# A change to a kernel

A Trainium2 kernel in raw Bass. Each change is traced through the code before it is run; then its result is given, and at the end why.

## The inputs

From the reference program:

~~~python
kernel_name = 'mk_xattn_seq_d2_seqx_r4_8b6be6'
~~~

The reference program's inputs, by name, type and shape:

~~~text
x: float32 [2, 512, 512]
ctx_1024: float32 [2, 1024, 256]
pos_1xS: int32 [1, 512]
mask_BxS_ik0: int32 [2, 512]
L0_xattn_ln_in_w: float32 [512]
L0_xattn_ln_post_attn_w: float32 [512]
L0_xattn_ln_post_cross_w: float32 [512]
L0_xattn_v_qkv: float32 [512, 1536]
L0_xattn_l_qkv: float32 [512, 1536]
L0_xattn_v_dense: float32 [512, 512]
L0_xattn_l_dense: float32 [512, 512]
L0_xattn_cq_w: float32 [512, 256]
L0_xattn_ckv_w: float32 [256, 512]
L0_xattn_cdense_w: float32 [256, 512]
L0_xattn_v_gate: float32 [512, 1376]
L0_xattn_v_up: float32 [512, 1376]
L0_xattn_v_down: float32 [1376, 512]
L0_xattn_l_gate: float32 [512, 1376]
L0_xattn_l_up: float32 [512, 1376]
L0_xattn_l_down: float32 [1376, 512]
L1_xattn_W_mem: float32 [512, 256]
L1_xattn_W_gate: float32 [512, 1024]
L1_xattn_b_gate: float32 [512]
L1_xattn_norm_w: float32 [512]
~~~

## The kernel

This version passes the check below. Parts that the changes do not touch are left out, as marked.

~~~python
import numpy as np
import concourse.bass as bass
from concourse import mybir
from contextlib import ExitStack
F32 = mybir.dt.float32
F32R = mybir.dt.float32r
BF16 = mybir.dt.bfloat16
I32 = mybir.dt.int32
U32 = mybir.dt.uint32
ALU = mybir.AluOpType
ACT = mybir.ActivationFunctionType
AX = mybir.AxisListType.X
P = 128
B, L, H = 2, 512, 512
T = B * L // P
TB = L // P
KH = H // P
NH = 16
HD = H // NH
C = 256
KC = C // P
CHD = C // NH
M = 1024
MT = M // P
F = 1376
EPS = 1e-6
NEG = -1e30
PAIRS = NH // 2
UNITS = B * PAIRS
SLOTS = 4
ONES = 96
FS = [384, 384, 384, 224]
NORMS = ["in", "cross", "mlp"]
TURNS = [(s, t) for s in NORMS for t in range(T)]
turn_no = {k: i for i, k in enumerate(TURNS)}
SMALL = 16 * (3 + B)
def rotary_table():
    inv = (1.0 / np.float32(10000.0) ** (np.arange(0, HD, 2, dtype=np.float32) / np.float32(HD))).astype(np.float32)
    a = np.outer(np.arange(L, dtype=np.float32), inv).astype(np.float32)
    return np.concatenate([np.cos(a), np.sin(a), -np.sin(a)], axis=1).astype(np.float32)
def raw32(ap):
    return ap.bitcast(F32)
def attention_steps(per_unit):
# ... lines 44 to 69 left out
def xattn_kernel(nc, x, ctx_in, pos, tt, ln_in_w, ln_attn_w, ln_cross_w, v_qkv, l_qkv, v_dense, l_dense,
                 cq_w, ckv_w, cdense_w, v_gate, v_up, v_down, l_gate, l_up, l_down,
                 W_mem, W_gate, b_gate, norm_w, out):
    x_d = x.rearrange("b l h -> (b l) h")
    ctx_d = ctx_in.rearrange("b m c -> (b m) c")
    out_d = out.rearrange("b l h -> (b l) h")
    table = nc.inline_tensor(rotary_table(), name="rotary_table")
    table_d = table.ap() if hasattr(table, "ap") else table
    qkv_w, dense_w = [l_qkv, v_qkv], [l_dense, v_dense]
    gate_w, up_w, down_w = [l_gate, v_gate], [l_up, v_up], [l_down, v_down]
    def scratch(name, shape, dt=F32):
        return nc.dram_tensor(name, shape, dt, kind="Internal").ap()
    q_scr = scratch("q_scr", [2, H, B * L])
    k_scr = scratch("k_scr", [2, H, B * L])
    v_scr = scratch("v_scr", [B * L, NH * 64], F32)
    cq_scr = scratch("cq_scr", [2, C, B * L])
    ck_scr = scratch("ck_scr", [2, C, B * M])
    cv_scr = scratch("cv_scr", [B * M, NH * 32], F32)
    ctxT_scr = scratch("ctxT_scr", [2, P, KC, B * M])
    ctx = ExitStack()
    with ctx:
        def sem(name):
            return ctx.enter_context(nc.semaphore(name))
        base = (nc.sbuf_base + 31) // 32 * 32
        place = [base]
        def sb_at(name, shape, dt, offset):
            return nc.alloc_sbuf_tensor_at(name, shape, dt, offset=offset)
        def keep(name, shape, dt):
            words = int(np.prod(shape[1:])) * (2 if dt == BF16 else 4)
            t = sb_at(name, shape, dt, place[0])
            place[0] += (words + 31) // 32 * 32
            return t
        def area(size):
            at = place[0]
            place[0] += size
            return at
        hs = keep("hs", [P, T, H], F32)
        actT_hi = keep("actT_hi", [P, KH, B * L], F32R)
        actT_lo = keep("actT_lo", [P, KH, B * L], F32R)
        ident = keep("ident", [P, P], F32)
# ... lines 110 to 112 left out
        w_row = keep("w_row", [P, H], F32)
        rot = keep("rot", [P, TB, 3 * HD // 2], F32)
        pos_i = keep("pos_i", [P, TB], I32)
# ... lines 116 to 131 left out
        KB = 1024
# ... lines 133 to 144 left out
        ctxT_hi = sb_at("ctxT_hi", [P, KC, B * M], F32R, base + 16 * KB)
        ctxT_lo = sb_at("ctxT_lo", [P, KC, B * M], F32R, base + 32 * KB)
# ... lines 147 to 188 left out
        def mem_at(name, shape, dt, cursor=mem):
            t = sb_at(name, shape, dt, cursor[0])
            cursor[0] += int(np.prod(shape[1:])) * 4
            return t
        mcT_hi = mem_at("mcT_hi", [P, KC, B * M], F32R)
        mcT_lo = mem_at("mcT_lo", [P, KC, B * M], F32R)
        mc_hi = mem_at("mc_hi", [P, MT, C], F32R)
        mc_lo = mem_at("mc_lo", [P, MT, C], F32R)
        mc_raw = mem_at("mc_raw", [P, MT, C], F32)
# ... lines 198 to 212 left out
        def ps(name, shape):
            return ctx.enter_context(nc.psum_tensor(name, shape, F32))
        banks = [ps("work0", [P, H]), ps("work1", [P, H]), ps("pair0", [P, 2, H]), ps("pair1", [P, 2, H]),
                 ps("acc0", [P, H]), ps("acc1", [P, H])]
        W0, W1, PR0, PR1, A0, A1 = range(6)
# ... lines 218 to 220 left out
        filled_as = {}
        def claim(pe, product, place_):
            n = fills[place_]
            fills[place_] += 1
            assert product not in filled_as, product
            filled_as[product] = (place_, n)
            if n:
                pe.wait_ge(bank_freed[place_], n)
            return banks[place_]
        def fill_done(mm, product):
            mm.then_inc(bank_filled[filled_as[product][0]], 1)
        def wait_filled(eng, product):
            place_, n = filled_as[product]
            eng.wait_ge(bank_filled[place_], n + 1)
            return banks[place_]
        def free(ins, product):
            ins.then_inc(bank_freed[filled_as[product][0]], 1)
        def wait_emptied(eng, product):
            place_, n = filled_as[product]
            eng.wait_ge(bank_freed[place_], n + 1)
        consts_ready = sem("consts_ready")
        rot_ready = sem("rot_ready")
        small_in = sem("small_in")
        masks_ready = sem("masks_ready")
        w_row_in = sem("w_row_in")
        ctx_in_s = [sem(f"ctx_in{i}") for i in range(4)]
        x_in = [sem(f"x_in{t}") for t in range(T)]
        raw_in = [sem(f"raw_in{i}") for i in range(2)]
        weights_ready = [sem(f"weights_ready{i}") for i in range(2)]
        high_copied = [sem(f"high_copied{i}") for i in range(2)]
        small_w_in = sem("small_w_in")
        small_w_ready = sem("small_w_ready")
        hi_done = sem("hi_done")
        stage_out = [sem(f"stage_out{i}") for i in range(2)]
        v_out = [sem(f"v_out{i}") for i in range(2)]
        ctxT_out = sem("ctxT_out")
        squares_done = sem("squares_done")
        rstd_done = sem("rstd_done")
        xs_done = sem("xs_done")
        by_sin_done = sem("by_sin_done")
        rotated = sem("rotated")
        stack_in = [sem(f"stack_in{i}") for i in range(SLOTS)]
# ... lines 263 to 268 left out
        stack_set = sem("stack_set")
        silu_done = sem("silu_done")
        hid_done = sem("hid_done")
        pool_chain = sem("pool_chain")
        dve_chain = sem("dve_chain")
        lmem_in = sem("lmem_in")
        mcT_in = sem("mcT_in")
        nmax_done = sem("nmax_done")
        exp_done = sem("exp_done")
        gate_in = sem("gate_in")
        gate_done = sem("gate_done")
        wm_hi_done = sem("wm_hi_done")
        wm_ready = sem("wm_ready")
        mc_in = sem("mc_in")
        mc_hi_done = sem("mc_hi_done")
        mc_ready = sem("mc_ready")
# ... lines 285 to 295 left out
        QKV = ("v", "k", "q")
        CQ_STEPS = [(b + 1) * TB + 2 for b in range(B)]
# ... lines 298 to 307 left out
        def weight_pieces(cut):
            s = cut_at[cut][0]
            if cut == "ckv":
                return [(ckv_hi[:, :, :], ckv_lo[:, :, :], ckv_raw[:, :, :])]
            if isinstance(cut, str):
                return [(qkv_hi[s][:, e, :, :], qkv_lo[s][:, e, :, :], qkv_raw[s][:, e, :, :]) for e in range(2)]
            fw = FS[cut[1]]
            a = KH * 2 * fw
            ends = [(P, 0, a // 2), (P, a // 2, a), (P, a, a + fw // P * H)]
            if fw % P:
                ends.append((fw % P, a + fw // P * H, a + (fw // P + 1) * H))
            return [(ff_hi[s][0:n, c0:c1], ff_lo[s][0:n, c0:c1], ff_raw[s][0:n, c0:c1]) for n, c0, c1 in ends]
# ... lines 320 to 328 left out
        def wait_weights(eng, cut):
            eng.wait_ge(weights_ready[cut_at[cut][0]], split_count[cut])
        self_steps = attention_steps(TB)
        cross_steps = attention_steps(MT)
        def three(pe, acc, stat, mov, first, last):
            s_hi, s_lo = stat
            m_hi, m_lo = mov
            pe.matmul(acc, s_hi, m_hi, start=first, stop=False)
            pe.matmul(acc, s_hi, m_lo, start=False, stop=False)
            return pe.matmul(acc, s_lo, m_hi, start=False, stop=last)
        def both(hi, lo, *key):
            return hi[key], lo[key]
        block = ctx.enter_context(nc.Block())
        @block.tensor
        def _(pe):
# ... lines 344 to 351 left out
            for n in range(B * M // L):
                for u in range(4 * n + 2, 4 * n + 4):
                    wait_emptied(pe, ("ctxT", u))
                for m in range(KC):
                    acc = claim(pe, ("kT", n, m), (A0, A1)[m])
# ... lines 357 to 366 left out
            def turn_act(stage, t):
                pe.wait_ge(xs_done, turn_no[(stage, t)] + 1)
                acc = claim(pe, ("actT", stage, t), t % 2)
                for k in range(KH):
                    mm = pe.transpose(acc[:, k * P:(k + 1) * P], xs[:, t % 2, k * P:(k + 1) * P], ident[:, :])
                fill_done(mm, ("actT", stage, t))
            for t in range(T):
                turn_act("in", t)
            def turn_rotated(c, t):
                pe.wait_ge(rotated, {"k": 0, "q": T}[c] + t + 1)
                acc = claim(pe, ("rotT", c, t), t % 2)
                for k in range(KH):
                    mm = pe.transpose(acc[:, k * P:(k + 1) * P], by_cos[:, t % 2, k * P:(k + 1) * P], ident[:, :])
                fill_done(mm, ("rotT", c, t))
# ... lines 381 to 397 left out
            def work_bank():
                work[0] += 1
                return work[0] % 2
# ... lines 401 to 489 left out
            for n in range(T + 3):
                if n < T:
                    wait_emptied(pe, ("self", "ctxT", n // TB, n % TB))
                    for e in range(2):
                        acc = claim(pe, ("dense", n, e), (A0, A1)[e])
# ... lines 495 to 513 left out
            for n in range(T + 2):
                if n < T:
                    wait_emptied(pe, ("cross", "ctxT", n // TB, n % TB))
                    acc = claim(pe, ("cdense", n), (A0, A1)[n % 2])
                    for k in range(KC):
# ... lines 519 to 581 left out
            for m in range(KC):
                acc = claim(pe, ("G", m), (A0, A1)[m])
                for k in range(KH):
                    mm = three(pe, acc[:, :], both(wm_hi, wm_lo, slice(None), k, slice(m * P, (m + 1) * P)),
                               both(wgT_hi, wgT_lo, slice(None), KH + k, slice(None)), k == 0, k == KH - 1)
                fill_done(mm, ("G", m))
            for b in range(B):
                for t in range((b + 1) * TB - 2, (b + 1) * TB):
                    wait_emptied(pe, ("hsT", t))
                for m in range(KC):
                    acc = claim(pe, ("qm", b, m), (PR0, PR1)[m])
                    for k in range(KH):
                        mm = three(pe, acc[:, 0, :], both(wm_hi, wm_lo, slice(None), k, slice(m * P, (m + 1) * P)),
                                   both(actT_hi, actT_lo, slice(None), k, slice(b * L, (b + 1) * L)), k == 0, k == KH - 1)
                    fill_done(mm, ("qm", b, m))
            pe.wait_ge(mcT_in, 32)
            for n in range(T + 2):
                if n < T:
                    b = n // TB
                    if n % TB == 0:
                        for m in range(KC):
                            wait_emptied(pe, ("qm", b, m))
                    acc = claim(pe, ("ms", n), (PR0, PR1)[n % 2])
                    for h in range(M // L):
                        c0 = b * M + h * L
                        for k in range(KC):
                            mm = three(pe, acc[:, h, :], both(qm_hi, qm_lo, slice(None), k, slice(n * P, (n + 1) * P)),
                                       both(mcT_hi, mcT_lo, slice(None), k, slice(c0, c0 + L)), k == 0, k == KC - 1)
                    fill_done(mm, ("ms", n))
                if n >= 2:
                    pe.wait_ge(am_done, n - 1)
                    acc = claim(pe, ("amT", n - 2), W0)
                    for k in range(KC):
                        mm = pe.transpose(acc[:, k * P:(k + 1) * P], am[:, k * P:(k + 1) * P], ident[:, :])
                    fill_done(mm, ("amT", n - 2))
                if 1 <= n <= T:
                    t = n - 1
# ... lines 619 to 641 left out
                if 1 <= n <= T:
                    t = n - 1
                    acc = claim(pe, ("gate", t), A1)
                    for k in range(KH):
                        three(pe, acc[:, :], both(actT_hi, actT_lo, slice(None), k, slice(t * P, (t + 1) * P)),
                              both(wgT_hi, wgT_lo, slice(None), k, slice(None)), k == 0, False)
                    pe.wait_ge(mc_ready, t // TB + 1)
                    acc = claim(pe, ("am", t), A0)
                    for m in range(MT):
                        if m % 4 == 0:
                            wait_emptied(pe, ("attnT", t, m // 4))
                        mm = three(pe, acc[:, 0:C], both(attnT_hi, attnT_lo, slice(None), m, slice(None)),
                                   both(mc_hi, mc_lo, slice(None), m, slice(None)), m == 0, m == MT - 1)
                    fill_done(mm, ("am", t))
        @block.scalar
        def _(act):
            def hi_part(product, dst, src_of):
                acc = wait_filled(act, product)
                hi_no[product] = len(hi_no) + 1
                act.activation(dst, src_of(acc), ACT.Copy).then_inc(hi_done, 1)
            def tiles(acc, n=KH):
                return acc[:, 0:n * P].rearrange("p (k t) -> p k t", k=n)
            def staged_hi(product, src_of=lambda a: a[:, :]):
                z = stage_no[product]
                if z >= 2:
                    act.wait_ge(stage_out[z % 2], 32 * (z // 2))
                hi_part(product, stage_hi[:, z % 2, :], src_of)
            def squares(stage, t, product):
                if product is None:
                    act.wait_ge(x_in[t], 16)
                else:
                    wait_emptied(act, product)
                before = NORMS.index(stage) * T + t
                if before:
                    act.wait_ge(squares_done, before)
                act.activation(square_out[:, :], hs[:, t, :], ACT.Square,
                               accum_out=sum_sq[:, NORMS.index(stage), t:t + 1]).then_inc(squares_done, 1)
            def act_hi(product, t, n=KH):
                hi_part(product, actT_hi[:, 0:n, t * P:(t + 1) * P], lambda a: tiles(a, n))
            def copy_high(cut, i=None):
                s = cut_at[cut][0]
                for hi, lo, raw in weight_pieces(cut)[slice(None) if i is None else slice(i, i + 1)]:
                    act.activation(hi, raw, ACT.Copy).then_inc(high_copied[s], 1)
            act.wait_ge(raw_in[1], 16)
            copy_high("ckv")
            for u in range(B * MT):
                hi_part(("ctxT", u), ctxT_hi[:, :, u * P:(u + 1) * P], lambda a: tiles(a, KC))
                if u % 2:
                    squares("in", u // 2, None)
            for n in range(B * M // L):
                for m in range(KC):
                    staged_hi(("kT", n, m))
            act.wait_ge(raw_in[0], 32)
            copy_high("v")
            act.wait_ge(consts_ready, 2)
            for u in range(B * MT):
                acc = wait_filled(act, ("cv", u))
                if u >= 2:
                    act.wait_ge(v_out[u % 2], 16 * (u // 2))
                free(act.activation(cv_tile[:, u % 2, :, 0:CHD], acc[:, 0, 0:C].rearrange("p (h d) -> p h d", h=NH),
                                    ACT.Copy), ("cv", u))
            act.wait_ge(ctxT_out, 32)
            for t in range(T):
                act_hi(("actT", "in", t), t)
            wait_filled(act, ("cv", B * MT - 1))
            act.wait_ge(raw_in[1], 16 + 32)
            copy_high("k")
            for c in ("k", "q"):
                for t in range(T):
                    staged_hi(("rotT", c, t))
                    if c == "k" and t == 0:
# ... lines 713 to 715 left out
            def attend(kind, steps, per_unit, uses_before):
                causal = kind == "self"
                scale = 1.0 / np.sqrt(HD if causal else CHD)
                for todo in steps:
                    for what, u, r in todo:
                        slot = u % SLOTS
                        if what == "max_rows":
# ... lines 723 to 735 left out
                            for part in range(2):
                                act.dma_start(raw32(q_st[slot][ONES + part:ONES + part + 1, :, :]),
                                              raw32(stage_hi[2 * part:2 * part + 2, v % 2, :])).then_inc(rows_in[slot], 16)
                        elif what == "probs":
                            n = u * per_unit + r
# ... lines 741 to 814 left out
            for m in range(KC):
                hi_part(("G", m), G_hi[:, m, :], lambda a: a[:, :])
            for m in range(KC):
                wait_filled(act, ("G", m))
            for b in range(B):
                for m in range(KC):
                    hi_part(("qm", b, m), qm_hi[:, m, b * L:(b + 1) * L], lambda a: a[:, 0, :])
            def context_hi(b):
                act.wait_ge(mc_in, 16 * (b + 1))
                if b:
                    wait_filled(act, ("am", b * TB - 1))
                act.activation(mc_hi[:, :, :], mc_raw[:, :, :], ACT.Copy).then_inc(mc_hi_done, 1)
            context_hi(0)
            for n in range(T + 2):
                if n >= 2:
                    hi_part(("amT", n - 2), amT_hi[:, :, :], lambda a: tiles(a, KC))
                if 1 <= n <= T:
                    for h in range(2):
                        hi_part(("attnT", n - 1, h), attnT_hi[:, 4 * h:4 * h + 4, :], lambda a: tiles(a, 4))
                if n < T:
                    acc = wait_filled(act, ("ms", n))
# ... lines 836 to 843 left out
                    act.wait_ge(gate_in, t + 1)
                    act.activation(stage1[:, :], stage0[:, :], ACT.Tanh, scale=0.5).then_inc(gate_done, 1)
                    act.wait_ge(fused_done, t + 1)
                    act.wait_ge(squares_done, 3 * T + t)
                    act.activation(square_out[:, :], xs[:, t % 2, :], ACT.Square,
                                   accum_out=sum_sq[:, 3, t:t + 1]).then_inc(squares_done, 1)
                if n == TB:
                    context_hi(1)
        @block.vector
        def _(dve):
            chain = [0]
            def link(ins):
                chain[0] += 1
                ins.then_inc(dve_chain, 1)
                dve.wait_ge(dve_chain, chain[0])
            def tiles(acc, n=KH):
                return acc[:, 0:n * P].rearrange("p (k t) -> p k t", k=n)
            def lo_part(product, dst, hi, src_of):
                dve.wait_ge(hi_done, hi_no[product])
                acc = banks[filled_as[product][0]]
                free(dve.tensor_tensor(dst, src_of(acc), hi.bitcast(F32), ALU.subtract), product)
            def staged_lo(product, src_of=lambda a: a[:, :]):
                z = stage_no[product]
                lo_part(product, stage_lo[:, z % 2, :], stage_hi[:, z % 2, :], src_of)
            def act_lo(product, t, n=KH):
                cols = slice(t * P, (t + 1) * P)
                lo_part(product, actT_lo[:, 0:n, cols], actT_hi[:, 0:n, cols], lambda a: tiles(a, n))
            def normed(stage, t):
                no = turn_no[(stage, t)]
                dve.wait_ge(rstd_done, no + 1)
                if no >= 2:
                    wait_filled(dve, ("actT", *TURNS[no - 2]))
                dve.scalar_tensor_tensor(out=xs[:, t % 2, :], in0=hs[:, t, :],
                                         scalar=rstd[:, NORMS.index(stage), t:t + 1], in1=w_row[:, :],
                                         op0=ALU.mult, op1=ALU.mult).then_inc(xs_done, 1)
            dve.wait_ge(small_in, SMALL)
            link(dve.tensor_scalar(eq_tmp[:, :], tt_next[:, :], 1.0, None, ALU.is_equal))
            link(dve.tensor_scalar(is_l[:, :], tt_now[:, :], 1.0, None, ALU.is_equal))
            link(dve.tensor_tensor(is_v[:, :], is_l[:, :], eq_tmp[:, :], ALU.mult))
            link(dve.tensor_scalar(is_l[:, :], is_v[:, :], -1.0, 1.0, ALU.mult, ALU.add))
            masks = [is_l, is_v]
            for u in range(B * MT):
                lo_part(("ctxT", u), ctxT_lo[:, :, u * P:(u + 1) * P], ctxT_hi[:, :, u * P:(u + 1) * P],
                        lambda a: tiles(a, KC))
            for n in range(B * M // L):
                for m in range(KC):
                    staged_lo(("kT", n, m))
            dve.wait_ge(w_row_in, 16)
            for t in range(T):
                normed("in", t)
                if t >= 1:
                    act_lo(("actT", "in", t - 1), t - 1)
            act_lo(("actT", "in", T - 1), T - 1)
            dve.wait_ge(rot_ready, 16 * TB)
            wait_filled(dve, ("cv", B * MT - 1))
            for v in range(2):
                dve.wait_ge(v_out[v], 16 * MT)
            done_mix = 0
            for ci, c in enumerate(QKV):
                for t in range(T):
                    for e in range(2):
                        acc = wait_filled(dve, ("qkv", c, t, e))
                        if c == "v":
                            if e == 0 and t >= 2:
                                dve.wait_ge(v_out[t % 2], 16 * (MT + t // 2))
                            if e == 0 and t < 2:
                                dve.wait_ge(consts_ready, 3)
# ... lines 911 to 940 left out
            def attend(kind, steps, per_unit):
                causal = kind == "self"
                before = 0 if causal else UNITS
                for todo in steps:
                    for what, u, r in todo:
# ... lines 946 to 986 left out
                        elif what == "turn_back":
                            acc = wait_filled(dve, (kind, "PVT", u))
                            pair = u % PAIRS
                            if u == PAIRS:
                                for i in range(TB):
                                    wait_filled(dve, (kind, "ctxT", 0, i))
                            if causal:
                                v4 = acc[:, :].rearrange("p (i j d) -> p i j d", i=TB, j=2)
# ... lines 995 to 1016 left out
            attend("self", self_steps, TB)
            dve.wait_ge(w_row_in, 32)
            for n in range(T + 3):
                if n < T:
# ... lines 1021 to 1034 left out
            attend("cross", cross_steps, MT)
            dve.wait_ge(w_row_in, 48)
            for n in range(T + 2):
                if n < T:
# ... lines 1039 to 1081 left out
            for g in range(KC + 2 * KH):
                hi, lo = (wmT_hi[:, g, :], wmT_lo[:, g, :]) if g < KC else (wgT_hi[:, g - KC, :], wgT_lo[:, g - KC, :])
                lo_part(("wT", g), lo, hi, lambda a: a[:, :])
            dve.wait_ge(wm_hi_done, 1)
            dve.tensor_tensor(wm_lo[:, :, :], wm_raw[:, :, :], wm_hi[:, :, :].bitcast(F32), ALU.subtract).then_inc(wm_ready, 1)
            for t in range(T):
                act_lo(("hsT", t), t)
            for m in range(KC):
                lo_part(("G", m), G_lo[:, m, :], G_hi[:, m, :], lambda a: a[:, :])
            for b in range(B):
                for m in range(KC):
                    cols = slice(b * L, (b + 1) * L)
                    lo_part(("qm", b, m), qm_lo[:, m, cols], qm_hi[:, m, cols], lambda a: a[:, 0, :])
            def context_lo(b):
                dve.wait_ge(mc_hi_done, b + 1)
                dve.tensor_tensor(mc_lo[:, :, :], mc_raw[:, :, :], mc_hi[:, :, :].bitcast(F32), ALU.subtract).then_inc(mc_ready, 1)
            context_lo(0)
            dve.wait_ge(w_row_in, 80)
            for n in range(T + 3):
                if 2 <= n < T + 2:
                    lo_part(("amT", n - 2), amT_lo[:, :, :], amT_hi[:, :, :], lambda a: tiles(a, KC))
                if n < T:
                    acc = wait_filled(dve, ("ms", n))
# ... lines 1105 to 1108 left out
                if 1 <= n <= T:
                    for h in range(2):
                        lo_part(("attnT", n - 1, h), attnT_lo[:, 4 * h:4 * h + 4, :], attnT_hi[:, 4 * h:4 * h + 4, :],
                                lambda a: tiles(a, 4))
                if n >= 3:
                    t = n - 3
                    dve.wait_ge(rstd_done, 3 * T + t + 1)
                    dve.scalar_tensor_tensor(out=xs[:, t % 2, :], in0=xs[:, t % 2, :], scalar=rstd[:, 3, t:t + 1],
                                             in1=w_row[:, :], op0=ALU.mult, op1=ALU.mult).then_inc(row_done, 1)
                if 2 <= n < T + 2:
                    t = n - 2
# ... lines 1120 to 1134 left out
                    dve.scalar_tensor_tensor(out=xs[:, t % 2, :], in0=stage0[:, :], scalar=0.5,
                                             in1=hs[:, t, :], op0=ALU.mult, op1=ALU.add).then_inc(fused_done, 1)
                if n < T:
                    dve.wait_ge(exp_done, n + 1)
# ... lines 1139 to 1143 left out
                    if t >= 1:
                        wait_filled(dve, ("amT", t - 1))
                    ins = dve.tensor_scalar(am[:, :], acc[:, 0:C], inv_den[:, t % 2, 0, 0:1], None, ALU.mult)
                    free(ins, ("am", t))
                    wait_emptied(dve, ("am", t))
                    dve.sem_inc(am_done, 1)
                if n == TB:
                    context_lo(1)
        @block.gpsimd
        def _(pool):
            chain = [0]
            def link(ins):
                chain[0] += 1
                ins.then_inc(pool_chain, 1)
                pool.wait_ge(pool_chain, chain[0])
            pool.memset(tt_next[:, :], 0).then_inc(next_zeroed, 1)
            link(pool.memset(ident[:, :], 0.0))
            pool.affine_select(out=ident[:, :], in_=ident[:, :], compare_op=ALU.not_equal, fill=1.0, base=0,
                               pattern=[[-1, P]], channel_multiplier=1).then_inc(consts_ready, 1)
            pool.memset(cv_tile[:, :, :, CHD:2 * CHD], 1.0).then_inc(consts_ready, 1)
            link(pool.memset(minus_half[:, :], -0.5))
            pool.wait_ge(small_in, SMALL)
            for i in range(TB):
                pool.indirect_dma_start(rot[:, i, :], None, table_d[:, :],
                                        bass.IndirectOffsetOnAxis(ap=pos_i[:, i:i + 1].bitcast(U32), axis=0))\
                    .then_inc(rot_ready, 16)
            def split(hi, lo, raw, ready):
                link(pool.tensor_copy(hi, raw))
                pool.tensor_tensor(lo, raw, hi.bitcast(F32), ALU.subtract).then_inc(ready, 1)
            def take_rest(cut):
                s = cut_at[cut][0]
                for i, (hi, lo, raw) in enumerate(weight_pieces(cut)):
                    pool.wait_ge(high_copied[s], copy_before[cut] + i + 1)
                    pool.tensor_tensor(lo, raw, hi.bitcast(F32), ALU.subtract).then_inc(weights_ready[s], 1)
            def norm_scale(stage, t):
                i = NORMS.index(stage)
                pool.wait_ge(squares_done, i * T + t + 1)
                link(pool.tensor_scalar(sum_sq[:, i, t:t + 1], sum_sq[:, i, t:t + 1], 1.0 / H, EPS, ALU.mult, ALU.add))
                pool.tensor_tensor(rstd[:, i, t:t + 1], sum_sq[:, i, t:t + 1], minus_half[:, :], ALU.pow).then_inc(rstd_done, 1)
# ... lines 1183 to 1192 left out
            for t in range(T):
                norm_scale("in", t)
                if t == 1:
                    take_rest("v")
            wait_filled(pool, ("cv", B * MT - 1))
            pool.memset(v_tile[:, :, :, HD:64], 1.0).then_inc(consts_ready, 1)
            take_rest("k")
            done = 0
            for c in ("k", "q"):
                for t in range(T):
                    wait_emptied(pool, ("qkv", c, t, 1))
                    if t == 0 and c == "k":
                        pool.wait_ge(rot_ready, 16 * TB)
                    if done >= 2:
                        pool.wait_ge(rotated, done - 1)
                    m4 = mixed[:, t % 2, :].rearrange("p (h a d) -> p h a d", h=NH, a=2)
                    b4 = by_sin[:, t % 2, :].rearrange("p (h a d) -> p h a d", h=NH, a=2)
                    hd = HD // 2
                    sin = rot[:, t % TB, hd:2 * hd].unsqueeze(1).to_broadcast([P, NH, hd])
                    nsin = rot[:, t % TB, 2 * hd:3 * hd].unsqueeze(1).to_broadcast([P, NH, hd])
                    pool.tensor_tensor(b4[:, :, 0, :], m4[:, :, 1, :], nsin, ALU.mult)
                    pool.tensor_tensor(b4[:, :, 1, :], m4[:, :, 0, :], sin, ALU.mult).then_inc(by_sin_done, 1)
# ... lines 1215 to 1217 left out
            for v in range(2):
                pool.wait_ge(v_out[v], 16 * (MT + T // 2))
            pool.wait_ge(by_sin_done, 2 * T)
            for s in range(SLOTS):
                pool.memset(raw32(k_st[s][ONES:ONES + 2, :, :]), 1.0).then_inc(stack_set, 1)
                pool.wait_ge(stack_set, s + 1)
            wait_filled(pool, ("qkv", "q", T - 1, 1))
# ... lines 1225 to 1231 left out
            for s in range(SLOTS):
                wait_filled(pool, ("self", "PV", UNITS - SLOTS + s))
                for r0 in (32, 64):
                    link(pool.memset(raw32(q_st[s][r0:r0 + 32, :, :]), 0.0))
                    link(pool.memset(raw32(k_st[s][r0:r0 + 32, :, :]), 0.0))
                pool.memset(raw32(k_st[s][ONES:ONES + 2, :, :]), 1.0).then_inc(stack_set, 1)
                pool.wait_ge(stack_set, SLOTS + s + 1)
            for t in range(T):
# ... lines 1240 to 1253 left out
        def _(sp):
            def rows(w):
                return w.rearrange("(k p) n -> p k n", p=P)
            def row_on_all(v):
                return v.rearrange("(a n) -> a n", a=1).to_broadcast([P, H])
            def load_cut(c):
                s = cut_at[c][0]
                for e in range(2):
                    if c == "dense":
                        src = rows(dense_w[e])
                    else:
                        j = ("q", "k", "v").index(c)
                        src = rows(qkv_w[e])[:, :, j * H:(j + 1) * H]
                    sp.dma_start(qkv_raw[s][:, e, :, :], src).then_inc(raw_in[s], 16)
            def load_context(d):
                sp.dma_start(ctx_tile[:, 2 * (d % 4):2 * (d % 4) + 2, :],
                             ctx_d[2 * d * P:(2 * d + 2) * P, :].rearrange("(u p) c -> p u c", p=P)).then_inc(ctx_in_s[d % 4], 16)
            load_context(0)
            sp.dma_start(ckv_raw[:, :, :], rows(ckv_w)).then_inc(raw_in[1], 16)
            for d in range(1, 4):
                load_context(d)
            with nc.allow_non_contiguous_dma(reason="one small column per token tile"):
                sp.wait_ge(next_zeroed, 1)
                sp.dma_start(pos_i[:, :], pos.rearrange("a (i p) -> p (a i)", p=P)).then_inc(small_in, 16)
                sp.dma_start(tt_now[:, :], tt.rearrange("b (i p) -> p (b i)", p=P)).then_inc(small_in, 16)
                shifted = tt.rearrange("b (i p) -> p b i", p=P)
                sp.dma_start(tt_next[0:P - 1, :].rearrange("p (b i) -> p b i", b=B), shifted[1:P, :, :]).then_inc(small_in, 16)
                for b in range(B):
                    sp.dma_start(tt_next[P - 1:P, b * TB:(b + 1) * TB - 1], shifted[0:1, b, 1:TB]).then_inc(small_in, 16)
            for d in range(4, B * MT // 2):
                wait_filled(sp, ("ctxT", 2 * (d - 4)))
                wait_filled(sp, ("ctxT", 2 * (d - 4) + 1))
                load_context(d)
                t = d - 4
                sp.dma_start(hs[:, t, :], x_d[t * P:(t + 1) * P, :]).then_inc(x_in[t], 16)
            for t in range(4, T):
                sp.dma_start(hs[:, t, :], x_d[t * P:(t + 1) * P, :]).then_inc(x_in[t], 16)
            sp.dma_start(w_row[:, :], row_on_all(ln_in_w)).then_inc(w_row_in, 16)
            load_cut("v")
            def store_staged(product, dst, view):
                z = stage_no[product]
                wait_emptied(sp, product)
                sp.dma_start(dst[0], view(raw32(stage_hi[:, z % 2, :]))).then_inc(stage_out[z % 2], 16)
                sp.dma_start(dst[1], view(raw32(stage_lo[:, z % 2, :]))).then_inc(stage_out[z % 2], 16)
            def stored(product):
                n = stage_no[product] + 1
                sp.wait_ge(stage_out[0], 32 * ((n + 1) // 2))
                sp.wait_ge(stage_out[1], 32 * (n // 2))
            def load_stack(kind, u, uses_before):
# ... lines 1303 to 1307 left out
                for row, part_q, part_k in ((0, 0, 0), (1, 0, 1), (2, 1, 0)):
                    feats = slice(2 * pair * w, (2 * pair + 2) * w)
                    sp.dma_start(raw32(q_st[slot][row * w:(row + 1) * w, :, :]),
                                 scr_q[part_q, feats, b * L:(b + 1) * L].rearrange("(j p) n -> p j n", j=2)).then_inc(stack_in[slot], 16)
                    sp.dma_start(raw32(k_st[slot][row * w:(row + 1) * w, :, 0:n_k]),
                                 scr_k[part_k, feats, b * n_k:(b + 1) * n_k].rearrange("(j p) n -> p j n", j=2)).then_inc(stack_in[slot], 16)
                if kind == "self":
                    src = v_scr[b * L:(b + 1) * L, pair * 128:(pair + 1) * 128].rearrange("(k p) c -> p k c", p=P)
                    dst = v_st[slot][:, :].rearrange("p (k c) -> p k c", k=TB)
                else:
                    src = cv_scr[b * M:(b + 1) * M, pair * 64:(pair + 1) * 64].rearrange("(k p) c -> p k c", p=P)
                    dst = v_st[slot][:, :].rearrange("p (k c) -> p k c", k=MT)
                sp.dma_start(dst, src).then_inc(stack_in[slot], 16)
            for n in range(B * M // L):
                for m in range(KC):
                    d = ck_scr[:, m * P:(m + 1) * P, n * L:(n + 1) * L]
                    store_staged(("kT", n, m), (d[0], d[1]), lambda a: a)
            wait_emptied(sp, ("ctxT", B * MT - 1))
            wait_emptied(sp, ("ctxT", B * MT - 2))
            sp.dma_start(ctxT_scr[0], raw32(ctxT_hi[:, :, :])).then_inc(ctxT_out, 16)
            sp.dma_start(ctxT_scr[1], raw32(ctxT_lo[:, :, :])).then_inc(ctxT_out, 16)
            wait_weights(sp, "ckv")
            load_cut("k")
            for u in range(B * MT):
                wait_emptied(sp, ("cv", u))
                sp.dma_start(cv_scr[u * P:(u + 1) * P, :], cv_tile[:, u % 2, :, :].rearrange("p h d -> p (h d)"))\
                    .then_inc(v_out[u % 2], 16)
            wait_weights(sp, "v")
            load_cut("q")
            for t in range(T):
                wait_emptied(sp, ("qkv", "v", t, 1))
                sp.dma_start(v_scr[t * P:(t + 1) * P, :], v_tile[:, t % 2, :, :].rearrange("p h d -> p (h d)"))\
                    .then_inc(v_out[t % 2], 16)
            for c, scr in (("k", k_scr), ("q", q_scr)):
                for t in range(T):
# ... lines 1343 to 1347 left out
                    if c == "q" and t == TB - 1:
                        stored(("rotT", "q", t))
                        for i in range(2):
                            sp.wait_ge(v_out[i], 16 * (MT + T // 2))
                        load_stack("self", 0, 0)
                        load_stack("self", 1, 0)
            stored(("rotT", "q", T - 1))
            for u in range(2, UNITS):
                load_stack("self", u, 0)
                if u == 5:
# ... lines 1358 to 1360 left out
                    wait_filled(sp, ("actT", "in", T - 1))
                    sp.dma_start(w_row[:, :], row_on_all(ln_cross_w)).then_inc(w_row_in, 16)
            for b in range(B):
                for m in range(KC):
# ... lines 1365 to 1388 left out
            for u in range(SLOTS, UNITS):
                load_stack("cross", u, UNITS // SLOTS)
                if u == 5:
# ... lines 1392 to 1394 left out
                    wait_filled(sp, ("actT", "cross", T - 1))
                    sp.dma_start(w_row[:, :], row_on_all(ln_attn_w)).then_inc(w_row_in, 16)
            wait_filled(sp, ("cross", "PV", UNITS - 1))
            for n in range(1, len(ff_cuts)):
                load_ff(n)
            wait_weights(sp, ff_cuts[-2])
            sp.dma_start(wg_raw[:, :, :], rows(W_gate)).then_inc(lmem_in, 16)
            sp.dma_start(wm_raw[:, :, :], rows(W_mem)).then_inc(lmem_in, 16)
            wait_filled(sp, ("actT", "mlp", T - 1))
            sp.dma_start(w_row[:, :], row_on_all(norm_w)).then_inc(w_row_in, 16)
            sp.dma_start(bias_row[:, :], row_on_all(b_gate)).then_inc(w_row_in, 16)
            wait_filled(sp, ("down", 1, len(FS) - 1, T - 1))
            for part, dst in enumerate((mcT_hi, mcT_lo)):
                sp.dma_start(raw32(dst[:, :, :]), ctxT_scr[part]).then_inc(mcT_in, 16)
            for b in range(B):
                if b:
                    sp.wait_ge(mc_ready, b)
                sp.dma_start(mc_raw[:, :, :], ctx_d[b * M:(b + 1) * M, :].rearrange("(m p) c -> p m c", p=P)).then_inc(mc_in, 16)
            for t in range(T):
                sp.wait_ge(row_done, t + 1)
                sp.dma_start(out_d[t * P:(t + 1) * P, :], xs[:, t % 2, :]).then_inc(result_out[t % 2], 16)
            for i in range(2):
                sp.wait_ge(result_out[i], 16 * T // 2)
_INS = ["x", "ctx_1024", "pos_1xS", "mask_BxS_ik0", "L0_xattn_ln_in_w", "L0_xattn_ln_post_attn_w",
# ... lines 1419 to 1422 left out
_OUTS = [((B, L, H), "float32")]
def kernel(**inputs):
# ... lines 1425 to 1430 left out
    for name in _INS:
        a = _np.ascontiguousarray(inputs[name])
        arrays[f"in_{name}_dram"] = a
        args.append(nc.dram_tensor(f"in_{name}_dram", a.shape, _mybir.dt.from_np(a.dtype), kind="ExternalInput").ap())
    for i, (shape, dtype) in enumerate(_OUTS):
        dt = _mybir.dt.from_np(_np.dtype(dtype))
        args.append(nc.dram_tensor(f"out_{i}_dram", shape, dt, kind="ExternalOutput").ap())
# ... lines 1438 to 1442 left out
~~~

## The check

Each version is built for the chip and then run in the instruction-level simulator with its race detector on. The run must end, and the outputs must be finite and agree with the reference within bounds. A version can fail by a data race, a semaphore race, a deadlock, NaN or inf, wrong values, a read of memory that it has not written, or a refusal by the build. The simulator fills memory that was never written with NaN and refuses most reads of bytes that still belong to an earlier tile.

## Change 1, to the kernel above

~~~diff
--- before.py
+++ after.py
@@ -85,7 +85,6 @@
     cq_scr = scratch("cq_scr", [2, C, B * L])
     ck_scr = scratch("ck_scr", [2, C, B * M])
     cv_scr = scratch("cv_scr", [B * M, NH * 32], F32)
-    ctxT_scr = scratch("ctxT_scr", [2, P, KC, B * M])
     ctx = ExitStack()
     with ctx:
         def sem(name):
@@ -253,7 +252,6 @@
         hi_done = sem("hi_done")
         stage_out = [sem(f"stage_out{i}") for i in range(2)]
         v_out = [sem(f"v_out{i}") for i in range(2)]
-        ctxT_out = sem("ctxT_out")
         squares_done = sem("squares_done")
         rstd_done = sem("rstd_done")
         xs_done = sem("xs_done")
@@ -272,7 +270,6 @@
         pool_chain = sem("pool_chain")
         dve_chain = sem("dve_chain")
         lmem_in = sem("lmem_in")
-        mcT_in = sem("mcT_in")
         nmax_done = sem("nmax_done")
         exp_done = sem("exp_done")
         gate_in = sem("gate_in")
@@ -594,13 +591,25 @@
                         mm = three(pe, acc[:, 0, :], both(wm_hi, wm_lo, slice(None), k, slice(m * P, (m + 1) * P)),
                                    both(actT_hi, actT_lo, slice(None), k, slice(b * L, (b + 1) * L)), k == 0, k == KH - 1)
                     fill_done(mm, ("qm", b, m))
-            pe.wait_ge(mcT_in, 32)
+            def turn_context(b):
+                pe.wait_ge(mc_in, 16 * (b + 1))
+                for g in range(TB):
+                    product = ("mcT", b, g)
+                    acc = claim(pe, product, (A0, A1)[g % 2])
+                    for k in range(KC):
+                        for u in range(2):
+                            mm = pe.transpose(acc[:, (2 * k + u) * P:(2 * k + u + 1) * P],
+                                              mc_raw[:, 2 * g + u, k * P:(k + 1) * P], ident[:, :])
+                    fill_done(mm, product)
+            turn_context(0)
             for n in range(T + 2):
                 if n < T:
                     b = n // TB
                     if n % TB == 0:
                         for m in range(KC):
                             wait_emptied(pe, ("qm", b, m))
+                        for g in range(TB - 2, TB):
+                            wait_emptied(pe, ("mcT", b, g))
                     acc = claim(pe, ("ms", n), (PR0, PR1)[n % 2])
                     for h in range(M // L):
                         c0 = b * M + h * L
@@ -653,6 +662,8 @@
                         mm = three(pe, acc[:, 0:C], both(attnT_hi, attnT_lo, slice(None), m, slice(None)),
                                    both(mc_hi, mc_lo, slice(None), m, slice(None)), m == 0, m == MT - 1)
                     fill_done(mm, ("am", t))
+                if n == TB - 2:
+                    turn_context(1)
         @block.scalar
         def _(act):
             def hi_part(product, dst, src_of):
@@ -686,13 +697,13 @@
             copy_high("ckv")
             for u in range(B * MT):
                 hi_part(("ctxT", u), ctxT_hi[:, :, u * P:(u + 1) * P], lambda a: tiles(a, KC))
-                if u % 2:
-                    squares("in", u // 2, None)
             for n in range(B * M // L):
                 for m in range(KC):
                     staged_hi(("kT", n, m))
             act.wait_ge(raw_in[0], 32)
             copy_high("v")
+            for t in range(T):
+                squares("in", t, None)
             act.wait_ge(consts_ready, 2)
             for u in range(B * MT):
                 acc = wait_filled(act, ("cv", u))
@@ -700,10 +711,9 @@
                     act.wait_ge(v_out[u % 2], 16 * (u // 2))
                 free(act.activation(cv_tile[:, u % 2, :, 0:CHD], acc[:, 0, 0:C].rearrange("p (h d) -> p h d", h=NH),
                                     ACT.Copy), ("cv", u))
-            act.wait_ge(ctxT_out, 32)
+            wait_filled(act, ("cv", B * MT - 1))
             for t in range(T):
                 act_hi(("actT", "in", t), t)
-            wait_filled(act, ("cv", B * MT - 1))
             act.wait_ge(raw_in[1], 16 + 32)
             copy_high("k")
             for c in ("k", "q"):
@@ -824,6 +834,11 @@
                 if b:
                     wait_filled(act, ("am", b * TB - 1))
                 act.activation(mc_hi[:, :, :], mc_raw[:, :, :], ACT.Copy).then_inc(mc_hi_done, 1)
+            def turned_context(b):
+                for g in range(TB):
+                    cols = slice((b * MT + 2 * g) * P, (b * MT + 2 * g + 2) * P)
+                    hi_part(("mcT", b, g), mcT_hi[:, :, cols], lambda a: a[:, :].rearrange("p (k t) -> p k t", k=KC))
+            turned_context(0)
             context_hi(0)
             for n in range(T + 2):
                 if n >= 2:
@@ -847,6 +862,8 @@
                     act.wait_ge(squares_done, 3 * T + t)
                     act.activation(square_out[:, :], xs[:, t % 2, :], ACT.Square,
                                    accum_out=sum_sq[:, 3, t:t + 1]).then_inc(squares_done, 1)
+                if n == TB - 2:
+                    turned_context(1)
                 if n == TB:
                     context_hi(1)
         @block.vector
@@ -876,18 +893,18 @@
                 dve.scalar_tensor_tensor(out=xs[:, t % 2, :], in0=hs[:, t, :],
                                          scalar=rstd[:, NORMS.index(stage), t:t + 1], in1=w_row[:, :],
                                          op0=ALU.mult, op1=ALU.mult).then_inc(xs_done, 1)
+            for u in range(B * MT):
+                lo_part(("ctxT", u), ctxT_lo[:, :, u * P:(u + 1) * P], ctxT_hi[:, :, u * P:(u + 1) * P],
+                        lambda a: tiles(a, KC))
+            for n in range(B * M // L):
+                for m in range(KC):
+                    staged_lo(("kT", n, m))
             dve.wait_ge(small_in, SMALL)
             link(dve.tensor_scalar(eq_tmp[:, :], tt_next[:, :], 1.0, None, ALU.is_equal))
             link(dve.tensor_scalar(is_l[:, :], tt_now[:, :], 1.0, None, ALU.is_equal))
             link(dve.tensor_tensor(is_v[:, :], is_l[:, :], eq_tmp[:, :], ALU.mult))
             link(dve.tensor_scalar(is_l[:, :], is_v[:, :], -1.0, 1.0, ALU.mult, ALU.add))
             masks = [is_l, is_v]
-            for u in range(B * MT):
-                lo_part(("ctxT", u), ctxT_lo[:, :, u * P:(u + 1) * P], ctxT_hi[:, :, u * P:(u + 1) * P],
-                        lambda a: tiles(a, KC))
-            for n in range(B * M // L):
-                for m in range(KC):
-                    staged_lo(("kT", n, m))
             dve.wait_ge(w_row_in, 16)
             for t in range(T):
                 normed("in", t)
@@ -1095,6 +1112,12 @@
             def context_lo(b):
                 dve.wait_ge(mc_hi_done, b + 1)
                 dve.tensor_tensor(mc_lo[:, :, :], mc_raw[:, :, :], mc_hi[:, :, :].bitcast(F32), ALU.subtract).then_inc(mc_ready, 1)
+            def turned_context(b):
+                for g in range(TB):
+                    cols = slice((b * MT + 2 * g) * P, (b * MT + 2 * g + 2) * P)
+                    lo_part(("mcT", b, g), mcT_lo[:, :, cols], mcT_hi[:, :, cols],
+                            lambda a: a[:, :].rearrange("p (k t) -> p k t", k=KC))
+            turned_context(0)
             context_lo(0)
             dve.wait_ge(w_row_in, 80)
             for n in range(T + 3):
@@ -1147,6 +1170,8 @@
                     free(ins, ("am", t))
                     wait_emptied(dve, ("am", t))
                     dve.sem_inc(am_done, 1)
+                if n == TB - 2:
+                    turned_context(1)
                 if n == TB:
                     context_lo(1)
         @block.gpsimd
@@ -1162,11 +1187,6 @@
                                pattern=[[-1, P]], channel_multiplier=1).then_inc(consts_ready, 1)
             pool.memset(cv_tile[:, :, :, CHD:2 * CHD], 1.0).then_inc(consts_ready, 1)
             link(pool.memset(minus_half[:, :], -0.5))
-            pool.wait_ge(small_in, SMALL)
-            for i in range(TB):
-                pool.indirect_dma_start(rot[:, i, :], None, table_d[:, :],
-                                        bass.IndirectOffsetOnAxis(ap=pos_i[:, i:i + 1].bitcast(U32), axis=0))\
-                    .then_inc(rot_ready, 16)
             def split(hi, lo, raw, ready):
                 link(pool.tensor_copy(hi, raw))
                 pool.tensor_tensor(lo, raw, hi.bitcast(F32), ALU.subtract).then_inc(ready, 1)
@@ -1197,6 +1217,11 @@
             wait_filled(pool, ("cv", B * MT - 1))
             pool.memset(v_tile[:, :, :, HD:64], 1.0).then_inc(consts_ready, 1)
             take_rest("k")
+            pool.wait_ge(small_in, SMALL)
+            for i in range(TB):
+                pool.indirect_dma_start(rot[:, i, :], None, table_d[:, :],
+                                        bass.IndirectOffsetOnAxis(ap=pos_i[:, i:i + 1].bitcast(U32), axis=0))\
+                    .then_inc(rot_ready, 16)
             done = 0
             for c in ("k", "q"):
                 for t in range(T):
@@ -1272,6 +1297,17 @@
             sp.dma_start(ckv_raw[:, :, :], rows(ckv_w)).then_inc(raw_in[1], 16)
             for d in range(1, 4):
                 load_context(d)
+            for d in range(4, B * MT // 2):
+                wait_filled(sp, ("ctxT", 2 * (d - 4)))
+                wait_filled(sp, ("ctxT", 2 * (d - 4) + 1))
+                load_context(d)
+                if d % 2:
+                    t = (d - 5) // 2
+                    sp.dma_start(hs[:, t, :], x_d[t * P:(t + 1) * P, :]).then_inc(x_in[t], 16)
+            load_cut("v")
+            for t in range(2, T):
+                sp.dma_start(hs[:, t, :], x_d[t * P:(t + 1) * P, :]).then_inc(x_in[t], 16)
+            sp.dma_start(w_row[:, :], row_on_all(ln_in_w)).then_inc(w_row_in, 16)
             with nc.allow_non_contiguous_dma(reason="one small column per token tile"):
                 sp.wait_ge(next_zeroed, 1)
                 sp.dma_start(pos_i[:, :], pos.rearrange("a (i p) -> p (a i)", p=P)).then_inc(small_in, 16)
@@ -1280,16 +1316,6 @@
                 sp.dma_start(tt_next[0:P - 1, :].rearrange("p (b i) -> p b i", b=B), shifted[1:P, :, :]).then_inc(small_in, 16)
                 for b in range(B):
                     sp.dma_start(tt_next[P - 1:P, b * TB:(b + 1) * TB - 1], shifted[0:1, b, 1:TB]).then_inc(small_in, 16)
-            for d in range(4, B * MT // 2):
-                wait_filled(sp, ("ctxT", 2 * (d - 4)))
-                wait_filled(sp, ("ctxT", 2 * (d - 4) + 1))
-                load_context(d)
-                t = d - 4
-                sp.dma_start(hs[:, t, :], x_d[t * P:(t + 1) * P, :]).then_inc(x_in[t], 16)
-            for t in range(4, T):
-                sp.dma_start(hs[:, t, :], x_d[t * P:(t + 1) * P, :]).then_inc(x_in[t], 16)
-            sp.dma_start(w_row[:, :], row_on_all(ln_in_w)).then_inc(w_row_in, 16)
-            load_cut("v")
             def store_staged(product, dst, view):
                 z = stage_no[product]
                 wait_emptied(sp, product)
@@ -1322,10 +1348,6 @@
                 for m in range(KC):
                     d = ck_scr[:, m * P:(m + 1) * P, n * L:(n + 1) * L]
                     store_staged(("kT", n, m), (d[0], d[1]), lambda a: a)
-            wait_emptied(sp, ("ctxT", B * MT - 1))
-            wait_emptied(sp, ("ctxT", B * MT - 2))
-            sp.dma_start(ctxT_scr[0], raw32(ctxT_hi[:, :, :])).then_inc(ctxT_out, 16)
-            sp.dma_start(ctxT_scr[1], raw32(ctxT_lo[:, :, :])).then_inc(ctxT_out, 16)
             wait_weights(sp, "ckv")
             load_cut("k")
             for u in range(B * MT):
@@ -1404,11 +1426,10 @@
             sp.dma_start(w_row[:, :], row_on_all(norm_w)).then_inc(w_row_in, 16)
             sp.dma_start(bias_row[:, :], row_on_all(b_gate)).then_inc(w_row_in, 16)
             wait_filled(sp, ("down", 1, len(FS) - 1, T - 1))
-            for part, dst in enumerate((mcT_hi, mcT_lo)):
-                sp.dma_start(raw32(dst[:, :, :]), ctxT_scr[part]).then_inc(mcT_in, 16)
             for b in range(B):
                 if b:
                     sp.wait_ge(mc_ready, b)
+                    wait_filled(sp, ("mcT", b - 1, TB - 1))
                 sp.dma_start(mc_raw[:, :, :], ctx_d[b * M:(b + 1) * M, :].rearrange("(m p) c -> p m c", p=P)).then_inc(mc_in, 16)
             for t in range(T):
                 sp.wait_ge(row_done, t + 1)
~~~

### Trace

1. The diff, hunk by hunk.
- `ctxT_scr`, `ctxT_out` and `mcT_in` go: the DRAM round trip of the transposed context is removed.
- PE: `pe.wait_ge(mcT_in, 32)` becomes `turn_context(0)`, which transposes `mc_raw` into `(A0, A1)[g % 2]` for g = 0..3. New `wait_emptied` on ("mcT", b, 2) and ("mcT", b, 3) precede the "ms" products. `turn_context(1)` is added at the end of trip `n == TB - 2`, that is n = 2.
- ACT: `squares("in", ...)` moves after `copy_high("v")`; `ctxT_out` is replaced by the last "cv" fill; `turned_context(0)` and `(1)` write `mcT_hi`.
- DVE: the mask work moves after the kT splits; `turned_context(0)` and `(1)` write `mcT_lo` and free A0/A1.
- Pool: the rotary gathers move after `take_rest("k")`.
- SP: loads are reordered, the scratch stores and loads go, and the second `mc_raw` load also waits for ("mcT", 0, 3).

2. Does any use of the removed names remain? Every printed one of `ctxT_scr`, `ctxT_out` and `mcT_in` is removed with its waits. `mcT_hi` and `mcT_lo` keep their allocation and get new writers on ACT and DVE.

3. Can `act_hi(("actT", "in", t), t)` overwrite context still being read? `hs` takes 8·512·4 = 16 KiB, so `actT_hi` at base + 16 KiB is the same 16 KiB as `ctxT_hi`, and `actT_lo` the same as `ctxT_lo`. The removed wait guarded the DMA store, which is gone. The remaining readers are PE's kT and cv matmuls. `wait_filled(act, ("cv", B * MT - 1))` comes after all of them, and the Trainium skill's page on TensorE says matmuls complete in program order. The DVE reads of `ctxT_hi` precede the PE's use of `ctxT_lo`. No race shows there.

4. SP's early order. d = 5 loads hs tile 0, d = 7 loads tile 1, then tiles 2..7 follow: eight tiles, each once, each on its own `x_in[t]`. `load_cut("v")` gains no wait that depends on a later engine. The small loads wait on `next_zeroed`, the first Pool instruction. The ACT squares now come after `raw_in[0]` reaches 32, which SP issues without needing them. Nothing circular appears.

5. The gathers on Pool now come after `take_rest("k")`. DVE waits `rot_ready` 16·TB = 64 after the last `act_lo` of "in". Pool needs `high_copied` from ACT's `copy_high("k")`, which needs raw_in[1] = 48 and the act_hi parts; SP supplies the former after the kT stores and the ckv weights. None of these needs DVE beyond the work in front of its `rot_ready` wait. The moved `small_in` wait has its loads already issued. This chain ends.

6. First trip of the new turning, b = 0. PE waits mc_in 16, then claims A0, A1, A0, A1. The preceding holders are G(0) on A0 and G(1) on A1; DVE frees both in its G loop, before its qm loop and `turned_context(0)`. Each group makes 2·2 transposes of 128 columns, 512 fp32 columns, one bank. The view "p (k t) -> p k t" with k = 2 gives 256 columns per k, matching `cols` of width 2·128. ACT's hi parts and DVE's lo parts run in the same product order, and `hi_no` is looked up by product, so it matches. The SP refill of `mc_raw` waits for mc_ready 1 and for ("mcT", 0, 3), hence for both the split and the last transpose. This half is sound.

7. Second turning, b = 1, at the end of PE trip n = 2. What holds A0 and A1 then? In trip 2, t = 1, PE runs:
`acc = claim(pe, ("gate", t), A1)` with `three(..., k == 0, False)`, and then `claim(pe, ("am", t), A0)` with `fill_done(mm, ("am", t))`.
So A0 holds am(1), filled. A1 holds gate(1), whose group is left open: its last argument is False, and no `fill_done` for gate(1) follows in the printed rest of the trip.

8. Can gate(1) be closed inside trip 2? The left-out lines 619 to 641 stand in front of this claim in the trip, and `fill_done` needs `filled_as[product]`, which the claim sets. Closing gate(1) there is therefore possible in trip 3 at the earliest. That fits the loop running to T + 2 and the amT transpose being for n - 2: the memory part of gate(1) needs amT(1), made in trip 3.

9. Now `turn_context(1)`. g = 0 claims A0 and waits for am(1) to be freed. DVE's am code, partly left out, ends in `free(ins, ("am", t))` before the added call, so this can pass. g = 1 claims A1. `claim` emits `pe.wait_ge(bank_freed[place_], n)` with n counting every earlier fill of A1. Counting from the start of the loop, gate(0) and gate(1) are the last two. The wait therefore requires the free of gate(1).

10. Can anything free gate(1) meanwhile? PE is stopped at this wait, before trip 3 and hence before gate(1) can be filled. On DVE, the gate work is in `if 2 <= n < T + 2: t = n - 2` (partly left out), so t = 1 belongs to n = 3. DVE's trip 2 now ends in `turned_context(1)`, whose g = 1 waits `hi_done` for ("mcT", 1, 1). ACT's trip 2 ends in its own `turned_context(1)`, where `wait_filled(act, ("mcT", 1, 1))` waits for a fill PE has not started. All three wait in a ring. Even without DVE's part, PE alone waits on a free of a product that only later PE instructions complete.

11. Could an extra increment on `bank_freed[A1]` satisfy the wait early? Each printed `free` is one per product, and the previous claim for gate(1) itself needed every earlier free, leaving none spare. gate(0) was closed in trip 2 and counts for the claim of gate(1), not for the next.

12. Remaining places: `wait_emptied(pe, ("mcT", 1, g))` at n = 4 is never reached. mc_in 32 is reached, since mc_ready 1 and ("mcT", 0, 3) both arrive before trip 2's end. Engines waiting on PE, SP's `row_done` among them, stop as well.

13. Weighing: steps 3 to 6 leave no earlier fault in the printed lines. The open gate(1) accumulation in A1 is met on every schedule, at mcT(1,1), with PE waiting for a free that needs its own later instructions. The forecast is a deadlock.

Verdict before the run: it deadlocks (chance of passing: 4 in 100).

### Result

The version deadlocked.

~~~text
DeadlockException: Deadlock detected!
simulate(): machine quiescent with 67 timeline(s) still parked — deadlock:
  core 0 I-12005: parked on SemWait { wait: SyncWait { sync_type: semaphore, id: 137, ant_name: Some("hi_done"), wait_mode: sem_ge_imm, wait_value: Some(183), wait_reg: None }, receive_overhead_ns: 7 }
  core 0 I-12564: parked on SemWait { wait: SyncWait { sync_type: semaphore, id: 142, ant_name: Some("squares_done"), wait_mode: sem_ge_imm, wait_value: Some(26), wait_reg: None }, receive_overhead_ns: 35 }
[cut]
~~~

## Trying a fix

Steps 9 and 10 found it: `hi_done` 183 is likely DVE's wait for ("mcT", 1, 1), `squares_done` 26 likely Pool's for final-norm tile 1; the remaining parked waits are cut. The second turning must avoid A1, at g = 1 and 3 alike; A0 is released each time.

~~~diff
--- before.py
+++ after.py
@@ -596,5 +596,5 @@
                 for g in range(TB):
                     product = ("mcT", b, g)
-                    acc = claim(pe, product, (A0, A1)[g % 2])
+                    acc = claim(pe, product, A0 if b else (A0, A1)[g % 2])
                     for k in range(KC):
                         for u in range(2):
~~~

For b = 1 all four groups use A0. The first waits for am(1), which DVE likely frees before its `turned_context(1)`; each later one waits for DVE's split of the group before. gate(1) stays open in A1 and closes in trip 3. Bank places and counts follow `filled_as`, so the other engines need no edit. The risk is a left-out order or a fault behind the deadlock; the short chain makes a pass likely. Chance of passing: 90 in 100.

The patched version passed the check.

The run confirms that the second turning completes on A0 alone, with outputs within bounds; the patched version was not run on a chip. It does not identify the parked waits: naming them rests on counts and calls that stand partly in left-out lines. The patch cures the fault. It gives up alternation between two banks for b = 1. Another place is PE's trip 3, just before the claim of gate(2), if the left-out lines close gate(1) there; the `turned_context(1)` calls of ACT and DVE would then have to move into their trips 3 as well. Left at the end of trip 2, they would wait for the turning before they split amT(1), which the closing of gate(1) likely needs. This was not run.

## Why change 1 failed

The rule is in `claim`: a product waits until every earlier fill of its place is freed. Before the change the transposed context came by DMA, so no product claimed A1 between gate(1) and its close. A chip would stall too (not run). Without the wait, the transposes would spoil gate(1)'s sum: by the Trainium skill's PSUM page, a write with `first_mm` overwrites, and one without it adds where the bit is set.

The trace in hindsight. The forecast was right, and by the real cause. Steps 7, 9 and 10 decided it and hold. Recounted: `hs`, `actT_hi` and `ctxT_hi` at 16 KiB each, `raw_in[1]` at 48, hs tiles 0 and 1 at d = 5 and 7, 512 columns per turned group.

Steps 8 and 10 leaned on left-out lines for the closing of gate(1) and for DVE's gate work, and said so. The patched version keeps the moved loads, gathers and squares of steps 3 to 6, and the check found no fault in them. No second fault showed.

To carry over. When new products are put into an existing PSUM bank inside a pipelined loop, check what the free of the product that holds the bank still needs. If it needs, directly or through another engine, an instruction that the claiming engine issues only after the claim, the claim can never be met; an accumulation group still open in the bank, which only later instructions of that engine close, is one such case.
